# A change to a kernel

A Trainium2 kernel in raw Bass. Each change is traced through the code before it is run; then its result is given, and at the end why.

## The inputs

From the reference program:

~~~python
kernel_name = 'mk_flamingo_gated_d2_seqx_r4_119c44'
~~~

The reference program's inputs, by name, type and shape:

~~~text
x: float32 [4, 512, 256]
ctx_1024: float32 [4, 1601, 256]
g_xattn: float32 [2]
g_ffn: float32 [2]
L0_xattn_Wq_c: float32 [256, 256]
L0_xattn_bq_c: float32 [256]
L0_xattn_Wk_s: float32 [256, 256]
L0_xattn_bk_s: float32 [256]
L0_xattn_Wv_s: float32 [256, 256]
L0_xattn_bv_s: float32 [256]
L0_xattn_Wq_s: float32 [256, 256]
L0_xattn_bq_s: float32 [256]
L0_xattn_Wk_c: float32 [256, 256]
L0_xattn_bk_c: float32 [256]
L0_xattn_Wv_c: float32 [256, 256]
L0_xattn_bv_c: float32 [256]
L0_xattn_Wg: float32 [256, 512]
L0_xattn_bg: float32 [256]
L0_ffn_router_w: float32 [256, 8]
L0_ffn_up_w: float32 [8, 256, 1024]
L0_ffn_down_w: float32 [8, 1024, 256]
L1_xattn_Wq: float32 [256, 256]
L1_xattn_bq: float32 [256]
L1_xattn_Wk: float32 [256, 256]
L1_xattn_bk: float32 [256]
L1_xattn_Wv: float32 [256, 256]
L1_xattn_bv: float32 [256]
L1_xattn_Wo: float32 [256, 256]
L1_xattn_bo: float32 [256]
L1_ffn_gate_w: float32 [256, 8]
L1_ffn_gate_b: float32 [8]
L1_ffn_w1: float32 [8, 256, 1024]
L1_ffn_b1: float32 [8, 1024]
L1_ffn_w2: float32 [8, 1024, 256]
L1_ffn_b2: float32 [8, 256]
~~~

## The kernel

This version passes the check below. Parts that the changes do not touch are left out, as marked.

~~~python
from contextlib import ExitStack
import numpy as np
import concourse.bass as bass
from concourse import mybir
F32 = mybir.dt.float32
F16 = mybir.dt.float16
I32 = mybir.dt.int32
F32R = mybir.dt.float32r
ALU = mybir.AluOpType
ACT = mybir.ActivationFunctionType
AX = mybir.AxisListType
P = 128
BATCH, TOK, D = 4, 512, 256
CTX = 1601
KD = D // P
TT = TOK // P
NT = BATCH * TT
CHUNKS = 4
CW = 2 * -(-CTX // (2 * CHUNKS))
CTXP = CHUNKS * CW
CLAST = CTX - (CHUNKS - 1) * CW
CT = -(-CTX // P)
CTX_C, CTX_R = 2 * KD, -(-CT // TT)
SLOTS = TT + 2
CREM = CTX - (CT - 1) * P
E, H = 8, 1024
HT = H // P
TOP = (4, 2)
EPS = 1e-5
SCALE = 1.0 / float(np.sqrt(np.float32(D)))
BLOCK = 256
BT = BLOCK // P
NB = BATCH * TOK // BLOCK
M = NB * BT
SPARE = BATCH * TOK
ROWS = SPARE + BLOCK
ROW = D + E
STAGE = 1024
NSTAGE = 3
_COLS = [
# ... lines 41 to 45 left out
COL = {}
# ... lines 47 to 50 left out
NCOL = _at
PAIRED = COL["bk_s"][0], COL["router1"][1]
def f32(ap):
    return ap.bitcast(F32)
class Queue:
    def __init__(self, sem):
        self.sem, self.steps, self.count = sem, [], 0
    def do(self, step, after=()):
        need = {}
        for sem, value in after:
            if value > need.get(sem.name, (None, 0))[1]:
                need[sem.name] = (sem, value)
        self.steps.append((step, list(need.values())))
        self.count += 1
        return (self.sem, self.count)
    def plain(self, step):
        self.steps.append(("plain", step))
    def only_if(self, register, above):
        self.steps.append(("if", register, above, self.count))
    def end_ifs(self):
        self.steps.append(("end", self.count))
    def last(self):
        return (self.sem, self.count)
    def emit(self, engine):
        self.at, self.registers = 0, {}
        self._emit(engine, {}, 0)
# ... lines 77 to 104 left out
class Loads:
    def __init__(self):
        self.steps, self.total = [], {}
    def do(self, dst, src, sem, after=()):
        self.total[sem.name] = self.total.get(sem.name, 0) + 16
        self.steps.append((dst, src, sem, list(after)))
        return (sem, self.total[sem.name])
    def emit(self, engine):
        passed = {}
        for dst, src, sem, after in self.steps:
            for s, value in after:
                if passed.get(s.name, 0) < value:
                    engine.wait_ge(s, value)
                    passed[s.name] = value
            engine.dma_start(dst, src).then_inc(sem, 16)
class Buf:
    def __init__(self, *aps):
        self.aps = aps
        self.ready, self.free = [], []
    @property
    def hi(self):
        return self.aps[0]
    @property
    def lo(self):
        return self.aps[1]
    @property
    def ap(self):
        return self.aps[0]
class Ring:
    def __init__(self, bufs):
        self.bufs, self.n = bufs, 0
    def take(self):
        b = self.bufs[self.n % len(self.bufs)]
        self.n += 1
        return b
def build(nc, t, out):
    ctx = ExitStack()
    with ctx:
        def sem(name):
            return ctx.enter_context(nc.semaphore(name))
        pe, act, dve, pool = (Queue(sem(f"{n}_steps")) for n in ("pe", "act", "dve", "pool"))
        loads = Loads()
        engines = (pe, act, dve, pool)
        def sb(name, shape, dtype=F32, stack=ctx):
            return stack.enter_context(nc.sbuf_tensor(name, shape, dtype))
        def pair(name, shape, stack=ctx):
            hi, lo = sb(name + "_hi", shape, F32R, stack), sb(name + "_lo", shape, F32R, stack)
            whole = tuple(slice(None) for _ in shape)
            return Buf(hi[whole], lo[whole])
        ps = ctx.enter_context(nc.psum_tensor("banks", [P, 8, 512], F32))
        small = sb("small", [P, NCOL])
# ... lines 156 to 162 left out
        before, ones, places, tiles_m = (half[:, i * P:i * P + n] for i, n in enumerate((P, P, P, M)))
        xn = Buf(sb("xn", [P, TT, ROW])[:, :, :])
        turned = pair("turned", [P, KD, TOK])
        chosen = sb("chosen", [P, NT, E], F16)
        earlier = sb("earlier", [P, NT + 1, E], F16)
        lists = sb("lists", [P, E * M])
        shared = [sb(f"onehot{i}", [P, E * P], F16) for i in range(2)]
        onehot = Ring([Buf(s[:, :].rearrange("p (e q) -> p e q", e=E)) for s in shared])
        pairwise = shared[0][:, :].bitcast(F32)
        above, same = (pairwise[:, i * TT * E * E:(i + 1) * TT * E * E].rearrange("p (t a b) -> p t a b", t=TT, a=E)
# ... lines 173 to 186 left out
            def __init__(self, name):
                self.stats = sb(name + "_stats", [P, TT, 6])
                self.moments = sb(name + "_moments", [P, TT, 2])
                self.rstd = sb(name + "_rstd", [P, TT])
                self.free = []
# ... lines 192 to 196 left out
        s_acc = [sem(f"residual_out{i}") for i in range(2)]
        slots = Ring([Buf(stage[:, i, :]) for i in range(NSTAGE)])
        for i, s in enumerate(slots.bufs):
            s.sem = sem(f"stage{i}_in")
        def col(name, i=None, n=1):
            a, b = COL[name]
            return small[:, a:b] if i is None else small[:, a + i:a + i + n]
        ident = col("ident")
        t_small = loads.do(small[:, :], t["small"], s_small)
        rows_d = [nc.dram_tensor(f"rows{i}", (ROWS, ROW), F32, kind="Internal").ap() for i in range(2)]
        acc_d = [nc.dram_tensor("residual0", (ROWS, D), F32, kind="Internal").ap(), out]
        t_half, t_b2 = (s_half, 16), (s_b2, 16)
        def later_loads():
            loads.do(half[:, :], t["half"], s_half)
            loads.do(b2[:, :], t["b2"], s_b2)
            zeros = f32(turned.hi).rearrange("p k t -> p (k t)")[:, 0:BT * ROW].rearrange("p (t d) -> p t d", t=BT)
            t_zero = dve.do(lambda e: e.memset(zeros, 0.0))
            for i in range(2):
                for d, w, q in ((rows_d[i], ROW, s_rows[i]), (acc_d[i], D, s_acc[i])):
                    turned.free.append(loads.do(d[SPARE:ROWS, :].rearrange("(t p) d -> p t d", p=P), zeros[:, :, 0:w],
                                                q, [t_zero]))
        t_mh = pool.do(lambda e: e.memset(minus_half[:, :], -0.5))
# ... lines 219 to 224 left out
        small_p.ready = [t_sp]
        def pcol(name, i, n):
            a = COL[name][0] - PAIRED[0] + i
            return small_p.hi[:, a:a + n], small_p.lo[:, a:a + n]
        def fetch(src, n):
            slot = slots.take()
            slot.ready = [loads.do(slot.ap[:, :n], src, slot.sem, slot.free)]
            return slot, n
        def convert(piece, hi, lo, after, first=dve, second=pool):
            slot, n = piece
            view = slot.ap[:, :n]
            if len(hi.shape) == 3:
                view = view.rearrange("p (a b) -> p a b", a=hi.shape[1])
            copy = (lambda e: e.activation(hi, view, ACT.Copy)) if first is act else (lambda e: e.tensor_copy(hi, view))
            made = first.do(copy, [*slot.ready, *after])
            made = second.do(lambda e: e.tensor_tensor(lo, view, f32(hi), ALU.subtract), [made, *after])
            slot.free = [made]
            return made
        def bring(src, n, hi, lo, after, first=dve, second=pool):
            return convert(fetch(src, n), hi, lo, after, first, second)
        def three(e, dst, lhs, rhs, first, last):
            for n, (a, b) in enumerate(((lhs[0], rhs[0]), (lhs[0], rhs[1]), (lhs[1], rhs[0]))):
                mm = e.matmul(dst, a, b, start=first and n == 0, stop=last and n == 2, skip_group_check=True)
            return mm
        def split(src, hi, lo, after, bias=None):
            if bias is None:
                a = act.do(lambda e: e.activation(hi, src, ACT.Copy), after)
                return dve.do(lambda e: e.tensor_tensor(lo, src, f32(hi), ALU.subtract), [a, *after])
            a = act.do(lambda e: e.activation(hi, src, ACT.Identity, bias=bias), after)
            return dve.do(lambda e: e.scalar_tensor_tensor(lo, src, bias, f32(hi), ALU.add, ALU.subtract), [a, *after])
        def norm_measure(nb, x, ready):
            for i in range(TT):
                v = dve.do(lambda e, i=i: e.bn_stats(nb.stats[:, i, :], x.ap[:, i, :]), [*ready, *nb.free])
            for i in range(TT):
                v = dve.do(lambda e, i=i: e.bn_aggr(nb.moments[:, i, :], nb.stats[:, i, :]), [v])
            v = dve.do(lambda e: e.tensor_scalar(nb.rstd[:, :], nb.moments[:, :, 1], EPS, None, ALU.add), [v])
            nb.ready = [pool.do(lambda e: e.tensor_tensor(nb.rstd[:, :], nb.rstd[:, :], minus_half[:, :], ALU.pow), [v, t_mh])]
        def norm_apply(nb, x):
            for i in range(TT):
                v1 = dve.do(lambda e, i=i: e.tensor_scalar(xn.ap[:, i, 0:D], x.ap[:, i, :], nb.moments[:, i, 0:1],
                                                           nb.rstd[:, i:i + 1], ALU.subtract, ALU.mult),
                            [*nb.ready, *x.ready, *xn.free])
            xn.ready, xn.free, nb.free = [v1], [], [v1]
        def norm_turn(dst, banks):
            made = []
            for k in range(KD):
                bank = banks.take()
                def turn(e, k=k, bank=bank):
                    for i in range(TT):
                        mm = e.transpose(bank.ap[:, i * P:(i + 1) * P], xn.ap[:, i, k * P:(k + 1) * P], ident)
                    return mm
                m = pe.do(turn, [*xn.ready, *bank.free])
                bank.free = [split(bank.ap, dst.hi[:, k, :], dst.lo[:, k, :], [m, *dst.free])]
                made += bank.free
            xn.free = [m]
            dst.ready, dst.free = made, []
        def barrier():
            return [q.last() for q in engines]
        class Operands:
            def __init__(self, layer, free):
                n = f"a{layer}_"
                self.layer, self.stack = layer, ExitStack()
                self.weights = pair(n + "weights", [P, t[f"aw{layer}"].shape[1]], self.stack)
                self.ctx_c = pair(n + "ctx_cols", [P, KD, CTXP], self.stack)
                self.ctx_r = pair(n + "ctx_rows", [P, CT, D], self.stack)
                for b in (self.weights, self.ctx_c, self.ctx_r):
                    b.free = list(free)
                self.w_ready = {}
                self.first = dve if layer == 0 else act
            def fetch_weights(self, i, first=None, second=pool):
                a, b = i * STAGE, (i + 1) * STAGE
                w, piece = self.weights, fetch(t[f"aw{self.layer}"][:, i * STAGE:(i + 1) * STAGE], STAGE)
                def rest():
                    self.w_ready[i] = [convert(piece, w.hi[:, a:b], w.lo[:, a:b], w.free, first or self.first, second)]
                return rest
            def load_weights(self, i, first=None, second=pool):
                self.fetch_weights(i, first, second)()
            def context(self, b, first=None, other=pool):
                c_, r_, first = self.ctx_c, self.ctx_r, first or self.first
                def some_cols(k, h, second):
                    half = CTXP // 2
                    c = slice(h * half, (h + 1) * half)
                    piece = fetch(t["ctx_cols"][b, :, k, c], half)
                    def rest():
                        ready = convert(piece, c_.hi[:, k, c], c_.lo[:, k, c], c_.free, first, second)
                        c_.ready = [*c_.ready, ready] if (k, h) != (0, 0) else [ready]
                    return rest
                def some_rows(a, second):
                    m = min(TT, CT - a)
                    piece = fetch(t["ctx_rows"][b, :, a:a + m, :], m * D)
                    def rest():
                        ready = convert(piece, r_.hi[:, a:a + m, :], r_.lo[:, a:a + m, :], r_.free, first, second)
                        r_.ready = [*r_.ready, ready] if a else [ready]
                    return rest
                return ([lambda k=k, h=h: some_cols(k, h, (pool, other)[h]) for k in range(KD) for h in range(2)]
                        + [lambda a=a: some_rows(a, (pool, other)[a // TT % 2]) for a in range(0, CT, TT)])
        def attention(layer, ops, start, x_d, x_there):
            st = ExitStack()
            two_way = layer == 0
            n = f"a{layer}_"
            gate_col = tanh_g[:, 2 * 0 + layer:2 * 0 + layer + 1]
            weights, ctx_c, ctx_r, w_ready = ops.weights, ops.ctx_c, ops.ctx_r, ops.w_ready
            xl = pair(n + "xl", [P, KD, TOK], st)
            y = None if two_way else pair(n + "y", [P, KD, TOK], st)
            s0, s1, s3, s4 = (pair(n + f"cols{i}", [P, KD, TOK], st) for i in range(4))
            s2 = turned
            probs = Ring([Buf(sb(n + f"probs{i}", [P, CTXP], F32, st)[:, :]) for i in range(2)])
            pt = Ring([pair(n + f"probs_t{i}", [P, TOK], st) for i in range(3)])
            pt_tail = pair(n + "probs_t_tail", [P, P], st)
            mixed = Ring([Buf(sb(n + f"mixed{i}", [P, D], F32, st)[:, :]) for i in range(2)])
            work = Buf(sb(n + "work", [P, KD, TOK], F32, st)[:, :, :])
            pc = Buf(sb(n + "pc", [P, TT, TOK], F32, st)[:, :, :]) if two_way else None
            xs_ = [Buf(sb(n + f"x{i}", [P, TT, D], F32, st)[:, :, :]) for i in range(2 if two_way else 3)]
            rrow = work.ap[0:1, 0, :]
            rcol = Buf(sb(n + "rcol", [P, TT], F32, st)[:, :])
            NS = 4
            cells = [[Buf(sb(n + f"cell{i}_{j}", [P, 2], F32, st)[:, :]) for j in range(NS)] for i in range(4)]
            top, nbias, sums, rinv = (Ring(c) for c in cells)
            everything = [xl, s0, s1, s3, s4, *xs_, work, rcol, *probs.bufs, *pt.bufs, pt_tail, *mixed.bufs]
            everything += [b for c in cells for b in c] + ([pc] if two_way else [y])
            for b in everything:
                b.free = list(start)
            s2.free = [*s2.free, *start]
            bank = [Buf(ps[:, i, :]) for i in range(8)]
            for b in bank:
                b.free = list(start)
            banks = Ring(bank[4:7])
            mix_bank = bank[7]
            score_banks = bank[:4]
            def wt(i, k, a=0, n=P):
                o = (i * KD + k) * D + a
                return weights.hi[:, o:o + n], weights.lo[:, o:o + n]
            def start_loads(number):
                for _ in range(number):
                    if to_load:
                        to_load.pop(0)()()
            def load_sel(b, which):
                s4.ready = [bring(t["ctx_picked"][b, which], KD * TOK, s4.hi, s4.lo, s4.free)]
            def project(w, src, dst, bias, ready=None):
                made = []
                for m in range(KD):
                    bk = banks.take()
                    def mms(e, m=m, bk=bk):
                        for k in range(KD):
                            mm = three(e, bk.ap, wt(w, k, m * P), (src.hi[:, k, :], src.lo[:, k, :]), k == 0, k == KD - 1)
                        return mm
                    p = pe.do(mms, [*w_ready[w // 2], *src.ready, *bk.free])
                    bk.free = [split(bk.ap, dst.hi[:, m, :], dst.lo[:, m, :], [p, *dst.free], bias and bias(m))]
                    made += bk.free
                src.free = [p]
                dst.ready, dst.free = made, []
                return p
            def query_bias(q, name):
                bk = banks.take()
                def mms(e):
                    for k in range(KD):
                        mm = three(e, bk.ap[0:1, :], pcol(name, k, 1), (q.hi[:, k, :], q.lo[:, k, :]), k == 0, k == KD - 1)
                    return mm
                p = pe.do(mms, [*small_p.ready, *q.ready, *bk.free])
                a = act.do(lambda e: e.activation(rrow, bk.ap[0:1, :], ACT.Copy), [p, *work.free])
                bk.free = [a]
                bk2 = banks.take()
                def turn(e):
                    for i in range(TT):
                        mm = e.transpose(bk2.ap[:, i:i + 1], rrow[:, i * P:(i + 1) * P], ident[0:1, 0:1])
                    return mm
                p2 = pe.do(turn, [a, *bk2.free])
                work.free = [p2]
                v = dve.do(lambda e: e.tensor_copy(rcol.ap, bk2.ap[:, 0:TT]), [p2, *rcol.free])
                bk2.free = [v]
                rcol.ready, rcol.free = [v], []
                return p
            class Tile:
                pass
            def scores(i, g):
                o = Tile()
                sb_free = [z for bk in score_banks for z in bk.free]
                def mms(e):
                    for c in range(CHUNKS):
                        for k in range(KD):
                            mm = three(e, ps[:, c, 0:CW], (g.hi[:, k, i * P:(i + 1) * P], g.lo[:, k, i * P:(i + 1) * P]),
                                       (ctx_c.hi[:, k, c * CW:(c + 1) * CW], ctx_c.lo[:, k, c * CW:(c + 1) * CW]),
                                       k == 0, k == KD - 1)
                    return mm
                p = pe.do(mms, [*g.ready, *ctx_c.ready, *sb_free])
                mx, nb, sm, ri = top.take(), nbias.take(), sums.take(), rinv.take()
                o.p, o.rinv = probs.take(), ri
                v = dve.do(lambda e: e.tensor_reduce(mx.ap[:, 0:1], ps[:, 0:CHUNKS, 0:CW], AX.XY, ALU.max), [p, *mx.free])
                r = rcol.ap[:, i:i + 1]
                v2 = dve.do(lambda e: e.tensor_tensor(mx.ap[:, 1:2], mx.ap[:, 0:1], r, ALU.add), [v, *rcol.ready])
                v3 = dve.do(lambda e: e.tensor_scalar(nb.ap[:, 0:1], r, mx.ap[:, 1:2], SCALE, ALU.subtract, ALU.mult),
                            [v2, *nb.free])
                rcol.free = [v3]
                o.peak, o.softmax = v, (i, mx, nb, sm, v3)
                o.scored = p
                return o
            def softmax(o):
                i, mx, nb, sm, v3 = o.softmax
                full = (CHUNKS - 1) * CW
                a1 = act.do(lambda e: e.activation(o.p.ap[:, 0:full].rearrange("p (c w) -> p c w", w=CW),
                                                   ps[:, 0:CHUNKS - 1, 0:CW], ACT.Exp, bias=nb.ap[:, 0:1], scale=SCALE,
                                                   accum_out=sm.ap[:, 0:1]), [v3, *o.p.free, *sm.free])
                a2 = act.do(lambda e: e.activation(o.p.ap[:, full:CTX], ps[:, CHUNKS - 1, 0:CLAST], ACT.Exp,
                                                   bias=nb.ap[:, 0:1], scale=SCALE, accum_out=sm.ap[:, 1:2]), [v3])
                mx.free, nb.free, sm.ready = [v3], [a2], [a2]
                o.sums = sm
                for bk in score_banks:
                    bk.free = [o.peak, a2]
                o.p.ready = [a1, a2]
            groups = [list(range(a, min(a + TT, CT))) for a in range(0, CT, TT)]
            def turn_probs(o):
                o.turned = []
                for kts in groups:
                    bk, dst = banks.take(), pt_tail if kts[-1] == CT - 1 else pt.take()
                    w = CREM if kts[-1] == CT - 1 else P
                    def mms(e, kts=kts, bk=bk, w=w):
                        for j, kt in enumerate(kts):
                            mm = e.transpose(bk.ap[0:w, j * P:(j + 1) * P], o.p.ap[:, kt * P:kt * P + w], ident)
                        return mm
                    p = pe.do(mms, [*o.p.ready, *bk.free])
                    c = len(kts) * P
                    s = split(bk.ap[0:w, 0:c], dst.hi[0:w, 0:c], dst.lo[0:w, 0:c], [p, *dst.free])
                    bk.free, dst.ready, dst.free = [s], [s], []
                    o.turned.append((kts, dst, w, dst.ready))
                o.p.free = [p]
            def mix(o):
                for kts, dst, w, ready in o.turned:
                    def mms(e, kts=kts, dst=dst, w=w):
                        for j, kt in enumerate(kts):
                            c = slice(j * P, (j + 1) * P)
                            mm = three(e, mix_bank.ap[:, 0:D], (dst.hi[0:w, c], dst.lo[0:w, c]),
                                       (ctx_r.hi[0:w, kt, :], ctx_r.lo[0:w, kt, :]), kt == 0, kt == CT - 1)
                        return mm
                    p = pe.do(mms, [*ready, *ctx_r.ready, *mix_bank.free])
                    dst.free = [p]
                sm, ri = o.sums, o.rinv
                v = dve.do(lambda e: e.tensor_tensor(ri.ap[:, 1:2], sm.ap[:, 0:1], sm.ap[:, 1:2], ALU.add), [*sm.ready, *ri.free])
                ri.ready = [dve.do(lambda e: e.reciprocal(ri.ap[:, 0:1], ri.ap[:, 1:2]), [v])]
                sm.free = [v]
                o.mixed = mixed.take()
                a = act.do(lambda e: e.activation(o.mixed.ap, mix_bank.ap[:, 0:D], ACT.Copy, scale=o.rinv.ap[:, 0:1]),
                           [p, *o.rinv.ready, *o.mixed.free])
                mix_bank.free = [a]
                o.rinv.free = [a]
                o.mixed.ready = [a]
                o.multiplied = p
            def turn_mixed(i, o, dst):
                bk = banks.take()
                def mms(e):
                    for k in range(KD):
                        mm = e.transpose(bk.ap[:, k * P:(k + 1) * P], o.mixed.ap[:, k * P:(k + 1) * P], ident)
                    return mm
                p = pe.do(mms, [*o.mixed.ready, *bk.free])
                c = slice(i * P, (i + 1) * P)
                s = split(bk.ap[:, 0:KD * P].rearrange("p (k q) -> p k q", k=KD), dst.hi[:, :, c], dst.lo[:, :, c],
                          [p, *(dst.free if i == 0 else [])])
                bk.free, o.mixed.free = [s], [p]
                dst.ready = [s]
            def attend(g, dst, fill):
                tiles = []
                for i in range(TT + 2):
                    if 1 <= i <= TT:
                        turn_probs(tiles[i - 1])
                    if i < TT:
                        tiles.append(scores(i, g))
                        ctx_c.free = g.free = [tiles[i].scored]
                    if i >= 2:
                        turn_mixed(i - 2, tiles[i - 2], dst)
                    if i < TT:
                        softmax(tiles[i])
                    fill(i)
                    if 1 <= i <= TT:
                        mix(tiles[i - 1])
                        ctx_r.free = [tiles[i - 1].multiplied]
                dst.free = []
            def load_x(b):
                xb = xs_[b % len(xs_)]
                src = x_d[b * TOK:(b + 1) * TOK, :].rearrange("(t p) d -> p t d", p=P)
                xb.ready, xb.free = [loads.do(xb.ap, src, s_x[b % len(xs_)], [*xb.free, *x_there])], []
                return xb
            if two_way:
                WQ, WK, WV, WQS, WKC, WVC, WG = range(7)
                names = ("bq_c", "bk_s", "bv_s")
            else:
                WQ, WK, WV, WO = range(4)
# ... lines 510 to 512 left out
            def project_queries(b):
                project(WQ, xls[b % 2], s0, lambda m: col(names[0], m))
            def project_keys(b):
                project(WK, s0, gs[b % 2], None)
                s0.free = [query_bias(s0, names[1])]
# ... lines 518 to 537 left out
            for b in range(BATCH):
                more = b + 1 < BATCH
                def back_keys():
                    project(WKC, xl, s3, lambda m: col("bk_c", m))
                    made = []
                    for h in range(2):
                        bk = banks.take()
                        def mms(e, h=h, bk=bk):
                            for j in range(2):
                                c = slice((2 * h + j) * P, (2 * h + j + 1) * P)
                                for k in range(KD):
                                    mm = three(e, bk.ap[:, j * D:(j + 1) * D], (xl.hi[:, k, c], xl.lo[:, k, c]),
                                               wt(WVC, k, 0, D), k == 0 and j == 0, k == KD - 1)
                            return mm
                        p = pe.do(mms, [*w_ready[WVC // 2], *xl.ready, *bk.free])
                        bk.free = [split(bk.ap, s0.hi[:, h, :], s0.lo[:, h, :], [p, *s0.free])]
                        made += bk.free
                    s0.ready, s0.free, xl.free = made, [], [p]
                def back_queries():
                    project(WQS, s4, s1, lambda m: col("bq_s", m))
# ... lines 558 to 561 left out
                if more:
                    def next_x(b=b):
                        nonlocal x_next
                        x_next = load_x(b + 1)
                    fills[TT - 1 if two_way else 0].append(next_x)
                    fills[TT].append(lambda: norm_measure(norm_in, x_next, x_next.ready))
                    fills[TT + 1].append(lambda: norm_apply(norm_in, x_next))
                    if not two_way:
                        to_load += ops.context(b + 1)
# ... lines 571 to 578 left out
                if two_way:
                    for which in range(2):
# ... lines 581 to 585 left out
                        for i in range(TT):
                            bk = score_banks[i]
                            def mms(e, i=i, bk=bk):
                                c = slice(i * P, (i + 1) * P)
                                for k in range(KD):
                                    mm = three(e, bk.ap, (s1.hi[:, k, c], s1.lo[:, k, c]),
                                               (s3.hi[:, k, :], s3.lo[:, k, :]), k == 0, k == KD - 1)
                                return mm
                            p = pe.do(mms, [*s1.ready, *s3.ready, *bk.free])
                            mx, nb, sm, ri = top.take(), nbias.take(), sums.take(), rinv.take()
                            pr = probs.take()
                            v = dve.do(lambda e, bk=bk, mx=mx: e.tensor_reduce(mx.ap[:, 0:1], bk.ap, AX.X, ALU.max),
                                       [p, *mx.free])
# ... lines 599 to 622 left out
                    project(WV, s2, s1, lambda m: col(names[2], m))
                    acc = score_banks[0:KD]
                    turned_pc = []
                    def turn_pc(j):
                        bk, dst = banks.take(), pt.take()
                        def mms(e):
                            for i in range(TT):
                                mm = e.transpose(bk.ap[:, i * P:(i + 1) * P], pc.ap[:, i, j * P:(j + 1) * P], ident)
                            return mm
                        p = pe.do(mms, [*pc.ready, *bk.free])
                        s = split(bk.ap, dst.hi, dst.lo, [p, *dst.free])
                        bk.free, dst.ready = [s], [s]
                        turned_pc.append((dst, p))
                    turn_pc(0)
                    turn_pc(1)
                    for j in range(TT):
                        dst = turned_pc[j][0]
                        def mms(e, j=j, dst=dst):
                            for m in range(KD):
                                o = (j % 2) * D + m * P
                                mm = three(e, acc[m].ap, (s0.hi[:, j // 2, o:o + P], s0.lo[:, j // 2, o:o + P]),
                                           (dst.hi, dst.lo), j == 0, j == TT - 1)
                            return mm
                        p = pe.do(mms, [*dst.ready, *s0.ready, *[z for q in acc for z in q.free]])
                        dst.free = [p]
                        if j + 2 < TT:
# ... lines 649 to 663 left out
                    made = []
                    gate_banks = [banks.take() for _ in range(KD)]
                    for src, f0 in ((s1, 0), (s3, KD)):
                        for m in range(KD):
                            bk = gate_banks[m]
                            def mms(e, m=m, bk=bk, src=src, f0=f0):
                                for k in range(KD):
                                    o = (WG * KD + f0 + k) * D + m * P
                                    mm = three(e, bk.ap, (weights.hi[:, o:o + P], weights.lo[:, o:o + P]),
                                               (src.hi[:, k, :], src.lo[:, k, :]), f0 + k == 0, f0 + k == 2 * KD - 1)
                                return mm
                            p = pe.do(mms, [*w_ready[WG // 2], *src.ready, *(bk.free if f0 == 0 else [])])
                            if f0:
                                a = act.do(lambda e, m=m, bk=bk: e.activation(work.ap[:, m, :], bk.ap, ACT.Tanh,
                                                                              bias=half_bg[:, m:m + 1], scale=0.5),
                                           [p, *work.free, t_bg])
                                bk.free = [a]
                                made.append(a)
                    t_gate = p
                    v = dve.do(lambda e: e.scalar_tensor_tensor(diff, work.ap, 1.0, diff, ALU.add, ALU.mult),
# ... lines 684 to 693 left out
                    for h in range(2):
                        bk = banks.take()
                        def turn(e, h=h, bk=bk):
                            for j in range(2):
                                c = slice((2 * h + j) * P, (2 * h + j + 1) * P)
                                for k in range(KD):
                                    o = j * D + k * P
                                    mm = e.transpose(bk.ap[:, o:o + P], work.ap[:, k, c], ident)
                            return mm
                        p = pe.do(turn, [*work.ready, *bk.free])
                        xs = xb.ap[:, 2 * h:2 * h + 2, :].rearrange("p t d -> p (t d)")
                        v = dve.do(lambda e, bk=bk, xs=xs: e.scalar_tensor_tensor(xs, bk.ap, gate_col, xs, ALU.mult, ALU.add),
# ... lines 706 to 711 left out
                else:
# ... lines 713 to 715 left out
                    for m in range(KD):
                        bk = banks.take()
                        def mms(e, m=m, bk=bk):
                            for k in range(KD):
                                mm = three(e, bk.ap, wt(WV, k, m * P), (s2.hi[:, k, :], s2.lo[:, k, :]), k == 0, k == KD - 1)
                            return mm
                        p = pe.do(mms, [*w_ready[WV // 2], *s2.ready, *bk.free])
                        v = dve.do(lambda e, m=m, bk=bk, xl_b=xl_b: e.scalar_tensor_tensor(
                            work.ap[:, m, :], bk.ap, col(names[2], m), f32(xl_b.hi)[:, m, :], ALU.add, ALU.add),
                            [p, *work.free])
                        bk.free = [v]
                        v = dve.do(lambda e, m=m, xl_b=xl_b: e.tensor_tensor(work.ap[:, m, :], work.ap[:, m, :],
                                                                             f32(xl_b.lo)[:, m, :], ALU.add), [v])
                        made.append(split(work.ap[:, m, :], y.hi[:, m, :], y.lo[:, m, :], [v, *y.free]))
                    s2.free = [p]
                    xl_b.free = [*xl_b.free, v]
# ... lines 732 to 737 left out
                    def output(xb=xb):
                        for h in range(2):
                            bk = banks.take()
                            def mms(e, h=h, bk=bk):
                                for j in range(2):
                                    c = slice((2 * h + j) * P, (2 * h + j + 1) * P)
                                    for k in range(KD):
                                        mm = three(e, bk.ap[:, j * D:(j + 1) * D], (y.hi[:, k, c], y.lo[:, k, c]),
                                                   wt(WO, k, 0, D), k == 0 and j == 0, k == KD - 1)
                                return mm
                            p = pe.do(mms, [*w_ready[WO // 2], *y.ready, *bk.free])
                            xs = xb.ap[:, 2 * h:2 * h + 2, :].rearrange("p t d -> p (t d)")
                            v = dve.do(lambda e, bk=bk, xs=xs: e.scalar_tensor_tensor(xs, bk.ap, gate_col, xs, ALU.mult,
# ... lines 751 to 765 left out
                if more:
                    for i in range(2):
                        fills[i].append(lambda: start_loads(1))
                    for i, piece in enumerate(pieces):
                        fills[i].append(piece)
                    xb = x_next
            if not two_way:
                pieces.pop(0)()
            core_done = barrier()
            st.close()
            ops.stack.close()
            return core_done, pieces, bank, banks
        routed = []
        def route(layer, b, xb, banks):
# ... lines 780 to 782 left out
            def find_logits():
                norm_turn(turned, banks)
                bk = banks.take()
                def mms(e):
                    for k in range(KD):
                        mm = three(e, bk.ap[0:E, :], pcol(f"router{layer}", k * E, E),
                                   (turned.hi[:, k, :], turned.lo[:, k, :]), k == 0, k == KD - 1)
                    return mm
                p = pe.do(mms, [*small_p.ready, *turned.ready, *bk.free])
                turned.free = [p]
                s["logits"] = act.do(lambda e: e.activation(logits_row, bk.ap[0:E, :], ACT.Copy), [p, *routed])
                bk.free = [s["logits"]]
            def choose():
                bk = banks.take()
                def turn(e):
                    for i in range(TT):
                        mm = e.transpose(bk.ap[:, i * E:(i + 1) * E], logits_row[:, i * P:(i + 1) * P], ident[0:E, 0:E])
                    return mm
                p = pe.do(turn, [s["logits"], *bk.free])
                lg = bk.ap[:, 0:TT * E].rearrange("p (t e) -> p t e", e=E)
                if layer == 0:
# ... lines 804 to 828 left out
            def weigh():
# ... lines 830 to 839 left out
                if layer == 0:
                    send_residual()
                bk = banks.take()
                def mms(e):
                    i = b * TT
                    e.matmul(bk.ap[:, 0:TT * E], before, chosen[:, i:i + TT, :].rearrange("p t e -> p (t e)"), start=True,
                             stop=False, skip_group_check=True)
                    return e.matmul(bk.ap[:, 0:TT * E], ones, earlier[:, i:i + TT, :].rearrange("p t e -> p (t e)"),
                                    start=False, stop=True, skip_group_check=True)
                p = pe.do(mms, [s["earlier"], t_half, *bk.free])
                v = dve.do(lambda e: e.scalar_tensor_tensor(place[:, :], bk.ap[:, 0:TT * E], 1.0,
                                                            ch.rearrange("p t e -> p (t e)"), ALU.add, ALU.mult), [p, *routed])
# ... lines 852 to 866 left out
            def send_residual():
                dst = acc_d[layer][b * TOK:(b + 1) * TOK, :].rearrange("(t p) d -> p t d", p=P)
                xb.free = [loads.do(dst, xb.ap, s_acc[layer], xb.ready)]
            def turn_weights():
                bk = banks.take()
                def turn(e):
                    for i in range(TT):
                        mm = e.transpose(bk.ap[0:E, i * P:(i + 1) * P], xn.ap[:, i, D:ROW], ident)
                    return mm
                p = pe.do(turn, [s["weights"], *bk.free])
                xn.free.append(p)
                s["turned"] = act.do(lambda e: e.activation(logits_row, bk.ap[0:E, :], ACT.Copy), [p, *routed])
                bk.free = [s["turned"]]
            def add_biases():
                for h in range(2):
                    bk = banks.take()
                    def mms(e, h=h, bk=bk):
                        for j in range(2):
                            c = slice((2 * h + j) * P, (2 * h + j + 1) * P)
                            mm = e.matmul(bk.ap[:, j * D:(j + 1) * D], logits_row[:, c], b2[:, :],
                                          start=j == 0, stop=True, skip_group_check=True)
                        return mm
                    p = pe.do(mms, [s["turned"], t_b2, *bk.free])
                    xs = xb.ap[:, 2 * h:2 * h + 2, :].rearrange("p t d -> p (t d)")
                    v = dve.do(lambda e, bk=bk, xs=xs: e.tensor_tensor(xs, xs, bk.ap, ALU.add), [p, *xb.ready])
# ... lines 892 to 894 left out
            def mark(i):
                oh = onehot.take()
                oh.ready = [dve.do(lambda e: e.tensor_tensor(
                    oh.ap, places.unsqueeze(1).to_broadcast([P, E, P]),
                    part_h[:, i, :].unsqueeze(2).to_broadcast([P, E, P]), ALU.is_equal), [s["part"], *xb.ready, *oh.free])]
                s[i] = oh
            def put(i):
                oh, bk = s[i], banks.take()
                def mms(e):
                    for x_ in range(E):
                        mm = e.matmul(bk.ap[:, x_ * M:(x_ + 1) * M], oh.ap[:, x_, :], tokens_at[:, i, x_, :],
                                      start=x_ == 0, stop=x_ == E - 1, skip_group_check=True)
                    return mm
                p = pe.do(mms, [s["at"], *oh.ready, *bk.free])
                before_ = [s["listed"]] if "listed" in s else routed
                if b == 0 and i == 0:
# ... lines 911 to 917 left out
            def weigh_and_place():
                weigh()
                if layer == 1:
                    turn_weights()
                mark(0)
            def put_first():
                if layer == 1:
                    add_biases()
                put(0)
                mark(1)
            def put_second():
                put(1)
                mark(2)
                mark(3)
            def put_rest():
                put(2)
                put(3)
            assert TT == 4
            return [find_logits, choose, weigh_and_place, put_first, put_second, put_rest]
        def finish_lists(banks):
            bk = banks.take()
            p = pe.do(lambda e: e.matmul(bk.ap[:, 0:E], ones, earlier[:, NT, :], start=True, stop=True,
                                         skip_group_check=True), [*routed, *bk.free])
            c = dve.do(lambda e: e.tensor_copy(counts_i[:, :], bk.ap[0:1, 0:E]), [p, *routed])
            bk.free = [c]
            spare = col("spare").unsqueeze(1).to_broadcast([P, E * NB, BT])
            ls = lists[:, :].rearrange("p (a t) -> p a t", t=BT)
            t_ = place3.rearrange("p (a t) -> p a t", t=BT)
            v = dve.do(lambda e: e.scalar_tensor_tensor(t_, ls, 0.0, spare, ALU.is_equal, ALU.mult), [*routed])
            v = dve.do(lambda e: e.scalar_tensor_tensor(list_i[:, :], lists[:, :], -1.0, place3, ALU.add, ALU.add), [v])
            return [v], [c]
        def experts(layer, start, pieces, bank, banks, prefetch):
            st = ExitStack()
            n = f"m{layer}_"
# ... lines 952 to 969 left out
            def free_memory(*bufs):
                for b in bufs:
                    b.free = list(start)
            free_memory(*ups, *downs)
            def fetch_expert(e_, piece):
                h = HT // 2
                if piece < KD:
                    return fetch(up_d[e_].rearrange("(k p) f -> p k f", p=P)[:, piece, :], H)
                a = (piece - KD) * h
                return fetch(down_d[e_].rearrange("(f p) d -> p f d", p=P)[:, a:a + h, :], h * D)
            def convert_expert(e_, piece, fetched, first=dve, second=dve):
                u, d, h = ups[e_ % 2], downs[e_ % 2], HT // 2
                if piece < KD:
                    u.ready = [convert(fetched, u.hi[:, piece, :], u.lo[:, piece, :], u.free, first, pool)]
                else:
                    a = (piece - KD) * h
                    d.ready = [convert(fetched, d.hi[:, a:a + h, :], d.lo[:, a:a + h, :], d.free, first, second)]
# ... lines 987 to 1005 left out
            def counters(e, r):
                for key in ("adds", "others0", "others1"):
                    r[key] = e.alloc_register(n + key)
                    e.reg_mov(r[key], 0)
            pool.plain(counters)
            def others_in(i):
                def step(e):
                    e.wait_ge(others[i].sem, e.snap(pool.registers[f"others{i}"]))
                    e.wait_ge(pool.sem, before_step)
                    return e.nop()
                before_step = pool.count
                return pool.do(step)
            def gather_done(e_, j):
                g = others[j % 2] if j else firsts[e_ % 2]
                g.ready = [others_in(j % 2) if j else (g.sem, g.count)]
                return g
# ... lines 1022 to 1024 left out
                def step(e):
                    for i in range(BT):
                        e.indirect_dma_start(out=g.ap[:, i, :], out_offset=None, in_=rows_d[layer],
                                             in_offset=bass.IndirectOffsetOnAxis(ap=rows[i], axis=0)).then_inc(g.sem, 16)
                    if j:
                        r = pool.registers[f"others{j % 2}"]
                        e.reg_add(r, r, 16 * BT)
                    e.wait_ge(pool.sem, before_step)
                    return e.nop()
# ... lines 1034 to 1040 left out
            def add_done():
                def step(e):
                    e.wait_ge(s_add, e.snap(pool.registers["adds"]))
                    e.wait_ge(pool.sem, before_step)
                    return e.nop()
                before_step = pool.count
                return pool.do(step)
            def add():
                def step(e):
                    for i in range(BT):
                        e.indirect_dma_start(out=acc_d[layer], out_offset=bass.IndirectOffsetOnAxis(ap=i_out.ap[:, i:i + 1], axis=0),
                                             in_=y.ap[:, i, :], in_offset=None, compute_op=ALU.add).then_inc(s_add, 16)
                    e.reg_add(pool.registers["adds"], pool.registers["adds"], 16 * BT)
                    e.wait_ge(pool.sem, before_step)
                    return e.nop()
                before_step = pool.count
                pool.do(step, [acc_ready, *y.ready, *i_out.ready])
            def now_is_before():
                w_prev.ready = [dve.do(lambda e: e.tensor_copy(w_prev.ap, w_now.ap), [*w_prev.free, *w_now.ready])]
                i_prev.ready = [dve.do(lambda e: e.tensor_copy(i_prev.ap, i_now.ap), [*i_prev.free, *i_now.ready])]
# ... lines 1061 to 1067 left out
                def turn(e):
                    for i in range(BT):
                        for k in range(KD):
                            c = k * BLOCK + i * P
                            mm = e.transpose(x_bank.ap[:, c:c + P], g.ap[:, i, k * P:(k + 1) * P], ident)
                    return mm
# ... lines 1074 to 1082 left out
                def mms(e):
                    for k in range(KD):
                        mm = three(e, dst, (u.hi[:, k, fs], u.lo[:, k, fs]), (xt.hi[:, k, :], xt.lo[:, k, :]),
                                   k == 0, k == KD - 1)
                    return mm
# ... lines 1088 to 1094 left out
            def down(e_, f):
                d, hb = downs[e_ % 2], hidden[f]
                def mms(e):
                    for i in range(BT):
                        mm = three(e, y_bank.ap[:, i * D:(i + 1) * D], (hb.hi[:, i * P:(i + 1) * P], hb.lo[:, i * P:(i + 1) * P]),
                                   (d.hi[:, f, :], d.lo[:, f, :]), f == 0 and i == 0, f == HT - 1)
                    return mm
                p = pe.do(mms, [*d.ready, *hb.ready, *y_bank.free])
                hb.free = d.free = y_bank.ready = [p]
            def block_out():
                for i in range(BT):
                    a = act.do(lambda e, i=i: e.activation(y.ap[:, i, :], y_bank.ap[:, i * D:(i + 1) * D], ACT.Copy,
                                                           scale=w_prev.ap[:, i:i + 1]),
                               [*y_bank.ready, *w_prev.ready, *y.free])
                v = dve.do(lambda e: e.tensor_copy(i_out.ap, i_prev.ap), [*i_prev.ready, *y.free])
                y_bank.free, w_prev.free, i_prev.free, y.ready, i_out.ready = [a], [a], [v], [a], [v]
# ... lines 1111 to 1115 left out
            def get_counts(e, r):
                for sem_, value in counts_ready:
                    e.wait_ge(sem_, value)
                for e_ in range(E):
                    r[e_] = e.snap(e.value_load(counts_i[0:1, e_:e_ + 1], min_val=0, max_val=BATCH * TOK))
# ... lines 1121 to 1188 left out
        def _(e):
            loads.emit(e)
            e.wait_ge(*done)
        @block.tensor
        def _(e):
            pe.emit(e)
        @block.scalar
        def _(e):
            act.emit(e)
        @block.vector
        def _(e):
            dve.emit(e)
        @block.gpsimd
        def _(e):
            pool.emit(e)
def columns(w):
    a, b = w.shape
    return w.reshape(a // P, P, b).transpose(1, 0, 2).reshape(P, -1)
def kernel(**inputs):
# ... lines 1208 to 1235 left out
    def vec(v):
        return v.reshape(-1, P).T
    def rows_of(v):
        return np.broadcast_to(v.reshape(1, -1), (P, v.size))
# ... lines 1240 to 1251 left out
    a["half"] = np.concatenate([np.triu(np.ones((P, P)), 1), np.ones((P, P)), np.tile(np.arange(P), (P, 1)),
                                np.tile(np.arange(M), (P, 1))], axis=1).astype(np.float16)
    nc = _bacc.Bacc("TRN2", target_bir_lowering=False, num_devices=1)
    arrays, handles = {}, {}
    for name, v in a.items():
        v = np.ascontiguousarray(v)
        arrays[f"in_{name}"] = v
        handles[name] = nc.dram_tensor(f"in_{name}", v.shape, mybir.dt.from_np(v.dtype), kind="ExternalInput").ap()
    out = nc.dram_tensor("out_x", (ROWS, D), F32, kind="ExternalOutput").ap()
# ... lines 1261 to 1264 left out
~~~

## The check

Each version is built for the chip and then run in the instruction-level simulator with its race detector on. The run must end, and the outputs must be finite and agree with the reference within bounds. A version can fail by a data race, a semaphore race, a deadlock, NaN or inf, wrong values, a read of memory that it has not written, or a refusal by the build. The simulator fills memory that was never written with NaN and refuses most reads of bytes that still belong to an earlier tile. The race detector takes semaphore waits and drains, with what follows from them, as order. Queue order serves between TensorE's matmuls and transposes, except in the row-tile case below; on another engine it does not order a compute instruction's write after an earlier compute instruction's read, whatever the distance. It also counts as data races, when nothing orders them, two engines on one PSUM bank and 32-partition quadrant, reads included; two matmuls from different row tiles of one tiling mode into one bank and quadrant; and two Pool instructions in which different Q7 cores both read or both write the same 16 partitions, the cores being counted from each operand's start partition. A wait on an engine's compute instruction covers its earlier compute instructions. Most reads of SBUF or PSUM bytes last written under another tensor's name are refused, padding included.

## Change 1, to the kernel above

~~~diff
--- before.py
+++ after.py
@@ -398,15 +398,14 @@
                 pass
             def scores(i, g):
                 o = Tile()
-                sb_free = [z for bk in score_banks for z in bk.free]
-                def mms(e):
-                    for c in range(CHUNKS):
+                for c in range(CHUNKS):
+                    def mms(e, c=c):
                         for k in range(KD):
                             mm = three(e, ps[:, c, 0:CW], (g.hi[:, k, i * P:(i + 1) * P], g.lo[:, k, i * P:(i + 1) * P]),
                                        (ctx_c.hi[:, k, c * CW:(c + 1) * CW], ctx_c.lo[:, k, c * CW:(c + 1) * CW]),
                                        k == 0, k == KD - 1)
-                    return mm
-                p = pe.do(mms, [*g.ready, *ctx_c.ready, *sb_free])
+                        return mm
+                    p = pe.do(mms, [*g.ready, *ctx_c.ready, *score_banks[c].free])
                 mx, nb, sm, ri = top.take(), nbias.take(), sums.take(), rinv.take()
                 o.p, o.rinv = probs.take(), ri
                 v = dve.do(lambda e: e.tensor_reduce(mx.ap[:, 0:1], ps[:, 0:CHUNKS, 0:CW], AX.XY, ALU.max), [p, *mx.free])
@@ -434,9 +433,9 @@
             groups = [list(range(a, min(a + TT, CT))) for a in range(0, CT, TT)]
             def turn_probs(o):
                 o.turned = []
-                for kts in groups:
-                    bk, dst = banks.take(), pt_tail if kts[-1] == CT - 1 else pt.take()
-                    w = CREM if kts[-1] == CT - 1 else P
+                for kts in [groups[-1], *groups[:-1]]:
+                    tail = kts[-1] == CT - 1
+                    bk, dst, w = (score_banks[-1], pt_tail, CREM) if tail else (banks.take(), pt.take(), P)
                     def mms(e, kts=kts, bk=bk, w=w):
                         for j, kt in enumerate(kts):
                             mm = e.transpose(bk.ap[0:w, j * P:(j + 1) * P], o.p.ap[:, kt * P:kt * P + w], ident)
@@ -446,6 +445,7 @@
                     s = split(bk.ap[0:w, 0:c], dst.hi[0:w, 0:c], dst.lo[0:w, 0:c], [p, *dst.free])
                     bk.free, dst.ready, dst.free = [s], [s], []
                     o.turned.append((kts, dst, w, dst.ready))
+                o.turned.append(o.turned.pop(0))
                 o.p.free = [p]
             def mix(o):
                 for kts, dst, w, ready in o.turned:
~~~

### Trace

1. The diff, hunk by hunk.
- Hunk 1 (`scores`): one TensorE step over four chunks becomes four steps. Step c writes `ps[:, c, 0:CW]` and waits on `score_banks[c].free` alone. `p` is now the last step.
- Hunk 2 (`turn_probs`): the tail group comes first and transposes into `score_banks[-1]` (PSUM bank 3) instead of a bank from `banks` (banks 4 to 6).
- Hunk 3: `o.turned.append(o.turned.pop(0))` moves the tail entry to the end of the list.

2. Numbers. CW = 2 * ceil(1601/8) = 402, CLAST = 1601 - 1206 = 395, CT = 13, CREM = 1601 - 1536 = 65, TT = 4. `groups` = [0..3], [4..7], [8..11], [12]. The tail is [12] with w = 65 and c = 128, so the transpose writes bank 3, partitions 0:65, columns 0:128, fp32. `Queue.do` increments once per step. Waits on TensorE's steps use a token it returns or the queue's own count, so three added steps per tile shift the counts consistently. `_emit` is partly left out; `before_step` counts belong to the pool queue, which gains no step.

3. Hunk 1, data. The closure binds `c=c`, and `i` and `g` are arguments of `scores`. `start` is `k == 0` per bank as before, so each bank's group opens with its own clear. The Trainium skill, page "TensorE: Matmul & The Clock Gate", states that matmuls start and finish in program order. `p` of chunk 3 therefore covers chunks 0 to 2 for `tensor_reduce(... [p, *mx.free])`, and for `ctx_c.free = g.free = [tiles[i].scored]`.

4. Hunk 1, removed waits. `sb_free` joined the four `free` lists. `softmax` sets all four alike: `bk.free = [o.peak, a2]`. Does chunk 0 still wait for `a1`, which reads banks 0 to 2? It waits on `a2`, issued after `a1` on ScalarE, and a wait on a compute instruction covers the engine's earlier compute instructions. For tile 0 of a later batch each score bank carries its own `free` from the `two_way` section, and each step writes only its own bank. The lines that set those lists are partly left out. The old join relied on the same lists, and every bank keeps its own entry.

5. Hunk 2, the tail transpose against earlier readers of bank 3. In `attend`, `softmax(tiles[i-1])` is traced in trip i-1 and `turn_probs(tiles[i-1])` opens trip i. At that moment `score_banks[3].free` = [peak, a2] of tile i-1. The step waits `[*o.p.ready, *bk.free]`, which is a1, a2 and peak. The VectorE max and the ScalarE exp of bank 3 are finished before the transpose overwrites columns 0:128.

6. The tail's readers against the next scores. `split` reads bank 3 first on ScalarE (`a`), then on VectorE with `[a, *after]`, so the two engines do not meet on the bank. Then `bk.free = [s]`, and `bk` is the same object as `score_banks[3]`, since `score_banks = bank[:4]` holds the same `Buf`s. `scores(i)` follows in the same trip, and chunk 3 waits on `s`. The list [peak, a2] is replaced, but `s` waits on `p`, which waited on both, so the order carries through.
- Trip 0: no `turn_probs`; chunks 0 to 3 wait on `start` or on earlier frees.
- Trip 1: tail of tile 0, then chunk 3 of tile 1 waits on that split.
- Trip 2: the same for tiles 1 and 2.
- Trip 4: tail of tile 3, no scores; bank 3 keeps `free = [s]`.

7. After trip 4, who next writes bank 3? In layer 0, `bk = score_banks[i]` with i = 3 waits `*bk.free`, which is `s`. `acc = score_banks[0:KD]` covers banks 0 and 1 only. In layer 1 the next batch's chunk 3 waits on it. `fill(i)` runs `back_keys`, `output` and the route pieces, whose printed lines take from `banks`. At the end `barrier()` collects the last step of every engine.

8. Written-bits of bank 3. The Trainium skill, page "PSUM — Partial Sum Buffer", states that a first matmul clears the bits of the whole bank on the quadrants it writes, so an open group in that bank would be broken. Is one open? Chunk 3's group closes at `k == KD - 1` inside its own step, before the transpose is issued, and the next group opens with `start` on all 128 partitions. The transpose lies between groups. Its input `o.p.ap[:, 1536:1601]` spans 128 partitions, a full row tile like the score matmuls. It reads columns that `a2` wrote (`full:CTX` = 1206:1601). Bank 3 is a slice of the same tensor `ps`, so no name changes. `split` reads only the 65 x 128 block just written.

9. `pt_tail` reuse. `dst.free` for the tail is set in `mix` as `[p]`. `mix(tiles[i-2])` is traced at the end of trip i-1, before `turn_probs` in trip i. The split waits `[p, *dst.free]`, so the overwrite follows the previous tile's tail matmul. The `pt` ring of three still gives one buffer to each of the three full groups.

10. Hunk 3. The list is built as tail, g0, g1, g2 and becomes g0, g1, g2, tail. `mix` then runs kt 0 to 12 in order, with `start` at `kt == 0` and `stop` at 12. Its last `p` is the tail's matmul step, which is the last issued, so the scaled copy and `o.multiplied` are covered. `o.p.free = [p]` is now g2's transpose step, the last reader of `o.p` on TensorE, and it covers the tail transpose issued earlier.

11. Ring phase. `turn_probs` takes three banks instead of four, so the phase of `banks` shifts for later users. Can a take hit a bank still in use? Printed users set `bk.free` before the next take, and `gate_banks` holds two of three banks with no take between. For `choose`, `weigh`, `put`, `add_biases` and `output` the lines that set `bk.free` are left out. The printed users depend on `free` lists and on no particular bank number.

12. Deadlock. Every token in an `after` list comes from a step already traced, so all waits point backwards in trace order and each queue is emitted in that order. In trip 1 TensorE runs the tail, g0 to g2, then chunks 0 to 3. Chunk 3 waits on the tail split, whose ScalarE and VectorE steps depend only on the tail transpose and the earlier mix. No cycle forms. No SBUF or PSUM is added.

13. Weighing. No race, unwritten read or value change follows from steps 3 to 12. The riskiest new access is chunk 3 of the next tile overwriting bank 3 while the tail split reads it. It is closed by `bk.free, dst.ready, dst.free = [s], [s], []` together with `*score_banks[c].free`. The remaining risk is the shifted ring phase meeting a `free` list in the omitted lines, which would show as a data race. The forecast is a pass.

Verdict before the run: it passes the check (chance of passing: 88 in 100).

### Result

The version passed the check.

## Why change 1 passed

A near version failed with a data race:

~~~text
PsumBankConflict: PSUM bank conflict (core 0): Activation READ(banks) and the earlier PE WRITE(banks) both use PSUM bank 7, partitions 0-31, and nothing orders them: the earlier instruction is PE instruction #191 and engine Activation is only synchronized with PE instructions through #178.
Prior Instruction I-598 :  PE Matmult out=[dt.float32@banks_set+3840:[[4096, 65], [1, 128]]] in=[dt.float32@small_set+474:[[602, 128], [1, 128]], dt.float32@a0_probs1_set+1536:[[1608, 128], [1, 65]]] start_tensor_calc=True stop_tensor_calc=True is_transpose=True tile_size=(128, 128) tile_position=(0, 0)  update:S[pe_steps]++1
[cut]
~~~

From that version to this one (the hunks that bear on the fault; 2 others are left out):

~~~diff
--- before.py
+++ after.py
@@ -350,7 +350,5 @@
                 b.free = list(start)
             banks = Ring(bank[4:7])
-            mix_bank, tail_bank = bank[7], Buf(ps[:, 7, D:D + P])
-            assert CT % TT == 1
-            tail_bank.free = list(start)
+            mix_bank = bank[7]
             score_banks = bank[:4]
             def wt(i, k, a=0, n=P):
@@ -401,13 +399,12 @@
             def scores(i, g):
                 o = Tile()
-                sb_free = [z for bk in score_banks for z in bk.free]
-                def mms(e):
-                    for c in range(CHUNKS):
+                for c in range(CHUNKS):
+                    def mms(e, c=c):
                         for k in range(KD):
                             mm = three(e, ps[:, c, 0:CW], (g.hi[:, k, i * P:(i + 1) * P], g.lo[:, k, i * P:(i + 1) * P]),
                                        (ctx_c.hi[:, k, c * CW:(c + 1) * CW], ctx_c.lo[:, k, c * CW:(c + 1) * CW]),
                                        k == 0, k == KD - 1)
-                    return mm
-                p = pe.do(mms, [*g.ready, *ctx_c.ready, *sb_free])
+                        return mm
+                    p = pe.do(mms, [*g.ready, *ctx_c.ready, *score_banks[c].free])
                 mx, nb, sm, ri = top.take(), nbias.take(), sums.take(), rinv.take()
                 o.p, o.rinv = probs.take(), ri
@@ -437,7 +434,7 @@
             def turn_probs(o):
                 o.turned = []
-                for kts in groups:
+                for kts in [groups[-1], *groups[:-1]]:
                     tail = kts[-1] == CT - 1
-                    bk, dst, w = (tail_bank, pt_tail, CREM) if tail else (banks.take(), pt.take(), P)
+                    bk, dst, w = (score_banks[-1], pt_tail, CREM) if tail else (banks.take(), pt.take(), P)
                     def mms(e, kts=kts, bk=bk, w=w):
                         for j, kt in enumerate(kts):
~~~

The change could most easily have broken where the tail transpose shares a PSUM bank with another user. The deciding rule comes from the Trainium skill, page "PSUM — Partial Sum Buffer": two engines on one bank and quadrant collide even at disjoint columns, so waits must follow the bank.

The near version put the tail in `Buf(ps[:, 7, D:D + P])`, a second `Buf` on the bank of `mix_bank`, with its own `free` list. The message's transpose writes at offset 3840 = 7 * 512 + 256, 65 partitions by 128 columns, from `a0_probs1` column 1536: the tail of an odd tile. The ScalarE read is the scaled copy in `mix` of the tile before, reading `mix_bank.ap[:, 0:D]`: the only other ScalarE read of bank 7, the tail's `split`, is ordered against the transposes through `p` and `tail_bank.free`, and the gap from #178 to #191 matches the 13 transposes of `turn_probs` that follow that `mix`. It waits on `[p, *o.rinv.ready, *o.mixed.free]`, nothing on TensorE later than its mix matmuls, and the transpose waits on `o.p.ready` and `tail_bank.free`, neither covering that copy.

This version uses `score_banks[-1]`, the same `Buf` the score matmuls use, so one list guards bank 3. The transpose waits on `[o.peak, a2]` through `*bk.free`; `bk.free, dst.ready, dst.free = [s], [s], []` then makes chunk 3 of the next tile wait on the split through `*score_banks[c].free`. Bank 7 has only `mix_bank` again. On a chip: not run.

The trace in hindsight. Steps 5 and 6 decided it: `bk` is the same `Buf` as `score_banks[3]`, so the transpose waits on [peak, a2] and the next chunk 3 waits on `s`. Steps 4, 7 and 11 rested partly on left-out lines: the `free` lists set in the `two_way` section, and those of `choose`, `weigh`, `put`, `add_biases` and `output`. Step 2 rested on `_emit`, partly left out. The pass settles, for the simulator run, step 11's doubt about the shifted ring phase and step 4's doubt about the per-bank waits at a batch's first tile.

To carry over. When a change moves a PSUM write into a bank that already has a user, check that it goes through the same `free` list as that bank's other readers and writers, in both directions; a separate list for disjoint columns of one bank leaves the two engines unordered where no wait covers the bank's other accesses.
